# Move expert-weight centring from VectorE to ScalarE and reorder the input and weight loads on the sync queue

A Trainium2 kernel in raw Bass, reviewed for correctness before it was run.

## The reference

~~~python
import numpy as np
import jax
import jax.numpy as jnp
def _softmax(x, axis=-1):
    return jax.nn.softmax(x, axis=axis)
def _gelu(x):
    return jax.nn.gelu(x, approximate=True)
def _silu(x):
    return jax.nn.silu(x)
def _sigmoid(x):
    return jax.nn.sigmoid(x)
def _layernorm(x, axis=-1, eps=1e-05):
    m = jnp.mean(x, axis=axis, keepdims=True)
    v = jnp.var(x, axis=axis, keepdims=True)
    return (x - m) / jnp.sqrt(v + eps)
def _scatter_add(tgt, idx, src, axis=0):
    return tgt.at[idx].add(src)
def _segment_sum(src, seg, n):
    return jax.ops.segment_sum(src, seg, n)
kernel_name = 'mk_metaformer_d1_conv_nchw256_r4_142b62'
def setup_inputs(seed: int=0):
    np.random.seed(seed)
    _w = jnp.asarray
    def _rec_inputs():
        import jax
        import jax.numpy as jnp
        _gk = jax.random.key(seed)
        x = -0.0003929 + 0.9999 * jax.random.normal(jax.random.fold_in(_gk, 1), (16, 64, 32, 32), jnp.float32)
        return x
    x = _rec_inputs()
    def _L0_conv_setup():
        import jax, jax.numpy as jnp
        import numpy as np
        from jax import lax
        DN = ('NCHW', 'OHWI', 'NCHW')
        key = jax.random.key(seed)
        k1, k2 = jax.random.split(key)
        N, C_IN, H, W, C_OUT, K = (16, 64, 32, 32, 64, 3)
        x = jax.random.normal(k1, (N, C_IN, H, W), dtype=jnp.float32)
        stdv = 1.0 / np.sqrt(C_IN * K * K)
        weight = jax.random.uniform(k2, (C_OUT, K, K, C_IN), dtype=jnp.float32, minval=-stdv, maxval=stdv)
        return {'x': x, 'weight': weight}
    _L0_conv_all = _L0_conv_setup()
    _L0_conv_in = {k: v for k, v in _L0_conv_all.items() if k in ('weight',)}
    del _L0_conv_all
    def _L0_ffn_setup():
        import math
        import jax, jax.numpy as jnp
        import numpy as np
        CAPACITY_FACTOR = 1.25
        TOP_K = 2
        LN_EPS = 1e-05
        def _layer_norm(x, gamma, beta):
            mu = jnp.mean(x, axis=-1, keepdims=True)
            var = jnp.var(x, axis=-1, keepdims=True)
            return (x - mu) * jax.lax.rsqrt(var + LN_EPS) * gamma + beta
        key = jax.random.key(seed)
        ks = jax.random.split(key, 4)
        B, S, D, F, E = (8, 1024, 64, 128, 8)
        x = jax.random.normal(ks[0], (B, S, D), dtype=jnp.float32)
        Wr = jax.random.normal(ks[1], (D, E), dtype=jnp.float32) / np.sqrt(D)
        br = jnp.zeros((E,), jnp.float32)
        W1 = jax.random.normal(ks[2], (E, D, F), dtype=jnp.float32) / np.sqrt(D)
        b1 = jnp.zeros((E, F), jnp.float32)
        W2 = jax.random.normal(ks[3], (E, F, D), dtype=jnp.float32) / np.sqrt(F)
        b2 = jnp.zeros((E, D), jnp.float32)
        gamma = jnp.ones((D,), jnp.float32)
        beta = jnp.zeros((D,), jnp.float32)
        return {'x': x, 'Wr': Wr, 'br': br, 'W1': W1, 'b1': b1, 'W2': W2, 'b2': b2, 'gamma': gamma, 'beta': beta}
    _L0_ffn_all = _L0_ffn_setup()
    _L0_ffn_in = {k: v for k, v in _L0_ffn_all.items() if k in ('Wr', 'br', 'W1', 'b1', 'W2', 'b2', 'gamma', 'beta')}
    del _L0_ffn_all
    return {'x': x, 'L0_conv_weight': _L0_conv_in['weight'], 'L0_ffn_Wr': _L0_ffn_in['Wr'], 'L0_ffn_br': _L0_ffn_in['br'], 'L0_ffn_W1': _L0_ffn_in['W1'], 'L0_ffn_b1': _L0_ffn_in['b1'], 'L0_ffn_W2': _L0_ffn_in['W2'], 'L0_ffn_b2': _L0_ffn_in['b2'], 'L0_ffn_gamma': _L0_ffn_in['gamma'], 'L0_ffn_beta': _L0_ffn_in['beta']}
def reference(x, L0_conv_weight, L0_ffn_Wr, L0_ffn_br, L0_ffn_W1, L0_ffn_b1, L0_ffn_W2, L0_ffn_b2, L0_ffn_gamma, L0_ffn_beta):
    import jax
    import jax.numpy as jnp
    def _L0_conv_ref(x, weight):
        import jax, jax.numpy as jnp
        import numpy as np
        from jax import lax
        DN = ('NCHW', 'OHWI', 'NCHW')
        xb = jnp.sign(x)
        wb = jnp.sign(weight)
        conv_sum = lax.conv_general_dilated(xb, wb, window_strides=(1, 1), padding=[(1, 1), (1, 1)], dimension_numbers=DN)
        xpad = jnp.pad(xb, ((0, 0), (0, 0), (0, 0), (1, 1)))
        xprod = xpad[..., :-2] * xpad[..., 1:-1] * xpad[..., 2:]
        wprod = jnp.prod(wb, axis=2)[:, :, None, :]
        conv_prod = lax.conv_general_dilated(xprod, wprod, window_strides=(1, 1), padding=[(1, 1), (0, 0)], dimension_numbers=DN)
        return 0.5 * (conv_sum - conv_prod)
    def _L0_ffn_ref(x, Wr, br, W1, b1, W2, b2, gamma, beta):
        import math
        import jax, jax.numpy as jnp
        import numpy as np
        CAPACITY_FACTOR = 1.25
        TOP_K = 2
        LN_EPS = 1e-05
        def _layer_norm(x, gamma, beta):
            mu = jnp.mean(x, axis=-1, keepdims=True)
            var = jnp.var(x, axis=-1, keepdims=True)
            return (x - mu) * jax.lax.rsqrt(var + LN_EPS) * gamma + beta
        B, S, D = x.shape
        E = Wr.shape[1]
        N = B * S
        K = TOP_K
        logits = jnp.mean(x, axis=1) @ Wr + br
        routing_weights = jax.nn.softmax(logits, axis=-1)
        capacity = float(math.ceil(N * CAPACITY_FACTOR / E))
        expected_loads = routing_weights.sum(axis=0) * (N / B)
        scale = jnp.where(expected_loads > capacity, capacity / expected_loads, 1.0)
        routing_weights = jax.nn.softmax(routing_weights * scale, axis=-1)
        rw_tok = jnp.broadcast_to(routing_weights[:, None, :], (B, S, E)).reshape(N, E)
        top_w, top_i = jax.lax.top_k(rw_tok, K)
        top_w = jax.nn.softmax(top_w, axis=-1)
        xf = x.reshape(N, D)
        h = jax.nn.gelu(jnp.einsum('nd,edf->enf', xf, W1) + b1[:, None, :], approximate=False)
        y = jnp.einsum('enf,efd->end', h, W2) + b2[:, None, :]
        w_dense = jnp.zeros((N, E), x.dtype).at[jnp.arange(N)[:, None], top_i].add(top_w)
        out = jnp.einsum('ne,end->nd', w_dense, y).reshape(B, S, D)
        out = _layer_norm(out + x, gamma, beta)
        return out
    def _gn(v, G=32, eps=1e-05):
        B_, C_, H_, W_ = v.shape
        g = v.reshape(B_, G, C_ // G, H_, W_)
        m = jnp.mean(g, axis=(2, 3, 4), keepdims=True)
        s = jnp.var(g, axis=(2, 3, 4), keepdims=True)
        return ((g - m) / jnp.sqrt(s + eps)).reshape(v.shape)
    def _ln_c(v, eps=1e-06):
        m = jnp.mean(v, axis=1, keepdims=True)
        s = jnp.var(v, axis=1, keepdims=True)
        return (v - m) / jnp.sqrt(s + eps)
    def _ln_t(v, eps=1e-05):
        m = jnp.mean(v, axis=-1, keepdims=True)
        s = jnp.var(v, axis=-1, keepdims=True)
        return (v - m) / jnp.sqrt(s + eps)
    def _to_tokens(v):
        B_, C_, H_, W_ = v.shape
        return v.reshape(B_, C_, H_ * W_).transpose(0, 2, 1)
    def _from_tokens(t, like):
        B_, C_, H_, W_ = like.shape
        return t.transpose(0, 2, 1).reshape(B_, C_, H_, W_)
    x = x + _L0_conv_ref(_ln_c(x), L0_conv_weight)
    t = _to_tokens(x)
    t = t + _L0_ffn_ref(_ln_t(t), L0_ffn_Wr, L0_ffn_br, L0_ffn_W1, L0_ffn_b1, L0_ffn_W2, L0_ffn_b2, L0_ffn_gamma, L0_ffn_beta)
    x = _from_tokens(t, x)
    return x
_drawn_inputs = setup_inputs
def setup_inputs(seed=0):
    import zlib
    import numpy as np
    out = dict(_drawn_inputs(seed))
    spreads = {'L0_ffn_br': (0.0, 0.1),
     'L0_ffn_b1': (0.0, 0.8),
     'L0_ffn_b2': (0.0, 0.8),
     'L0_ffn_gamma': (1.0, 0.6),
     'L0_ffn_beta': (0.0, 0.8)}
    factors = {'L0_ffn_Wr': 8.0}
    for name, (base, spread) in spreads.items():
        noise = np.random.default_rng([zlib.crc32(name.encode()), seed]).standard_normal(out[name].shape)
        drawn = base * np.exp(spread * noise) if base else spread * noise
        out[name] = jnp.asarray(drawn.astype(out[name].dtype))
    for name, factor in factors.items():
        out[name] = (out[name] * factor).astype(out[name].dtype)
    return out
~~~

## The kernel before

This version passed the check below.

Parts that the change does not touch are left out, as marked.

~~~python
from contextlib import ExitStack
import numpy as np
import concourse.bass as bass
from concourse import mybir
N_IMG, CH, H, W = 16, 64, 32, 32
TOK = H * W
PAIRS = N_IMG // 2
EXPERTS, FFN = 8, 128
HALF = TOK // 2
ROWS_HALF = H // 2
PW = W + 2
PADDED = (H + 2) * PW
REGIONS = 2 * PADDED
QUARTER = TOK // 4
EPS_LN = 1e-5
CAPACITY = float(-(-N_IMG * TOK * 5 // (4 * EXPERTS)))
RSTD_SCALE = 128.0
C_CENTER, C_SUM, C_IOTA8, C_PART, C_EYE, C_ONES = 0, 128, 160, 168, 169, 185
C_LOAD = C_ONES + 128
C_ID32 = C_LOAD + 16
C32 = C_ID32 + 128
C_NEGMEAN, C_SPREAD, C_ID16 = 0, 128, 640
C16 = C_ID16 + 64
GROUP = [(0, 1), (2, 3), (4, 5), (6, 7)]
GROUPS = len(GROUP)
GROUP += [(PAIRS + p,) for p in range(PAIRS)]
GROUP_OF = {n: g for g, members in enumerate(GROUP) for n in members}
SQ_SLOTS = 3
SQ_HALVES = (PAIRS - 1, 2 * PAIRS - 1)
SPREAD_BANK = (5, 5, 5, 0, 5, 2, 5, 2)
ASIDE = 3
DVE_EDGES = 3
FILL_START, FILL_CONV, FILL_SPREAD, FILL_ROUTE, FILL_LAST = 7, 4, (17, 3), (8, 3, 6, 1), (6, 12)
MAGIC = float(0x5F3759DF)
ZERO_OF = [0, 1, 1, 1, 2, 2, 2, 2]
# ... lines 36 to 59 left out
def metaformer(nc, x, conv_w, Wr, br, W1, b1, W2, b2, gamma, beta, const32, const16, out):
    F32, F16, I32, F8 = mybir.dt.float32, mybir.dt.float16, mybir.dt.int32, mybir.dt.float8e4
    ALU, ACT, AX = mybir.AluOpType, mybir.ActivationFunctionType, mybir.AxisListType
    LO, HI = slice(0, 64), slice(64, 128)
    IMG = (LO, HI)
    x_pairs = x.rearrange("(q b) c h w -> q (b c) (h w)", b=2)
    out_pairs = out.rearrange("(q b) c h w -> q (b c) (h w)", b=2)
    with ExitStack() as ctx:
        def sb(name, shape, dt=F32):
            return ctx.enter_context(nc.sbuf_tensor(name, shape, dt))
        def sem(name):
            return ctx.enter_context(nc.semaphore(name))
        xs = sb("xs", [128, PAIRS, TOK])
        us = sb("us", [128, PAIRS, TOK])
        conv16 = sb("conv16", [128, PAIRS, TOK], F16)
# ... lines 75 to 85 left out
        rstd_t = sb("rstd_t", [128, 2, HALF], F16)
        c32 = sb("c32", [128, C32])
        c16 = sb("c16", [128, C16], F16)
        cw = sb("cw", [64, 3, 3, 64])
        cws = sb("cws", [64, 3, 3, 64], F16)
        cwp = sb("cwp", [64, 3, 64], F16)
        cwo = sb("cwo", [64, 2, 3, 2, 2, 64], F16)
        cwT = sb("cwT", [128, 2, 3, 2, 64], F16)
        w1f = sb("w1f", [128, EXPERTS, FFN])
        w1sel = sb("w1sel", [128, 2, PAIRS, FFN])
        w2f = sb("w2f", [128, EXPERTS, CH])
        w2m = sb("w2m", [128, EXPERTS])
        w2sel = sb("w2sel", [128, 2, 2, PAIRS, CH])
        b1f = sb("b1f", [EXPERTS, FFN])
        b2f = sb("b2f", [EXPERTS, CH])
        b2m = sb("b2m", [EXPERTS, 1])
        wr = sb("wr", [128, EXPERTS])
        brs = sb("brs", [N_IMG, EXPERTS])
        gam = sb("gam", [128, 1])
        bet = sb("bet", [128, 1])
        warm = sb("warm", [128, 1])
        usum = sb("usum", [128, PAIRS])
        ublk = sb("ublk", [128, 2, PAIRS])
        logit, expo, weight = (sb(n, [N_IMG, 2, EXPERTS]) for n in ("logit", "expo", "weight"))
        relief = sb("relief", [N_IMG, EXPERTS])
        neg_top = sb("neg_top", [N_IMG, 2])
        total = sb("total", [N_IMG, 3])
        inverse = sb("inverse", [N_IMG, 3])
        top8 = sb("top8", [N_IMG, 8])
        top8_at = sb("top8_at", [N_IMG, 8], mybir.dt.uint32)
        top_shifted = sb("top_shifted", [N_IMG, 2])
        top_exp = sb("top_exp", [N_IMG, 2])
        diag = sb("diag", [N_IMG, 2, 2, N_IMG])
        picks = sb("picks", [128, 2, N_IMG])
        offs = sb("offs", [1, 2, 32], I32)
        hot = sb("hot", [EXPERTS, 32])
        wden = sb("wden", [EXPERTS, 2, N_IMG])
        b1sel = sb("b1sel", [128, 32])
        b2sel = sb("b2sel", [128, PAIRS])
        ps = ctx.enter_context(nc.psum_tensor("ps", [128, 8, 512], F32))
# ... lines 126 to 136 left out
        def out_spread_ps(p, h):
            return ps[:, 4 + 3 * (1 - h), :] if p < PAIRS - 2 else ps[:, 2 * (PAIRS - 1 - p) + h, :]
        s_x0 = [sem(f"x_half_loaded{h}") for h in range(2)]
        s_x = [sem(f"x_loaded{p}") for p in range(PAIRS)]
        s_c32 = sem("const32_loaded")
        s_c16c = sem("const16_loaded")
        s_id32 = sem("identity_loaded")
        s_cw = sem("conv_weights_loaded")
        s_w1 = sem("w1_loaded")
        s_w2 = sem("w2_loaded")
        s_w = sem("weights_loaded")
        s_zero = sem("zeroed")
        s_zero_v = sem("rstd_columns_zeroed")
# ... lines 150 to 202 left out
        def rows_of(p, region, h=None, shift=0):
            r0, r1 = (0, H) if h is None else (h * ROWS_HALF, (h + 1) * ROWS_HALF)
            grid = padded(signs[:, p, region * PADDED:(region + 1) * PADDED])
            return grid[:, 1 + r0:1 + r1, 1 + shift:1 + shift + W], edge[:, p % 2, r0:r1, :]
        def edge_product(engine, p, h=None):
            left, products = rows_of(p, 0, h, -1)
            right, _ = rows_of(p, 0, h, 1)
            return engine.tensor_tensor(out=products, in0=left, in1=right, op=ALU.mult)
        def sign_product(engine, p, h=None):
            middle, edges = rows_of(p, 0, h)
            products, _ = rows_of(p, 1, h)
            return engine.tensor_tensor(out=products, in0=edges, in1=middle, op=ALU.mult, saturate=False)
        @block.sync
        def _(sp):
            for h in range(2):
                at = slice(h * HALF, (h + 1) * HALF)
                sp.dma_start(xs[:, 0, at], x_pairs[0][:, at]).then_inc(s_x0[h], 16)
            for p in range(1, 4):
                sp.dma_start(xs[:, p, :], x_pairs[p]).then_inc(s_x[p], 16)
            def load_weights(p):
                if p == 1:
                    for b in range(2):
                        sp.dma_start(w1f[IMG[b], :, :], W1.rearrange("e d f -> d e f")).then_inc(s_w1, 16)
                elif p == 2:
                    sp.dma_start(w2f[:], W2.rearrange("e f d -> f e d")).then_inc(s_w2, 16)
                    sp.dma_start(b2f[:], b2).then_inc(s_w2, 16)
                elif p == 3:
                    sp.dma_start(c32[:, C_ID32:C32], const32[:, C_ID32:C32]).then_inc(s_id32, 16)
                    sp.dma_start(b1f[:], b1).then_inc(s_w, 16)
                    sp.dma_start(brs[:], br.rearrange("(o e) -> o e", o=1).broadcast_to([N_IMG, EXPERTS]))\
                        .then_inc(s_w, 16)
                elif p in (4, 5):
                    b = IMG[p - 4]
                    sp.dma_start(wr[b, :], Wr).then_inc(s_w, 16)
                    sp.dma_start(gam[b, :], gamma.rearrange("(d o) -> d o", o=1)).then_inc(s_w, 16)
                    sp.dma_start(bet[b, :], beta.rearrange("(d o) -> d o", o=1)).then_inc(s_w, 16)
            def stack_signs(p, b):
                shifted = signs[IMG[b], p, 1:PADDED].rearrange("q (o n) -> q o n", o=1)\
                    .broadcast_to([64, 2, PADDED - 1])
                dst = stack[IMG[1 - b], p % 3, b, :].rearrange("q (o n) -> q o n", o=2)[:, :, 0:PADDED - 1]
                sp.dma_start(dst, shifted).then_inc(s_stack[p % 3], 16)
            def stack_own(p, b, regions):
                at = slice(PADDED * regions[0], PADDED * (regions[-1] + 1))
                sp.dma_start(stack[IMG[b], p % 3, b, at], signs[IMG[b], p, at]).then_inc(s_stack[p % 3], 16)
            def stack_pair(p):
                if p == 0:
                    sp.wait_ge(s_sign0, 2)
                    for b in range(2):
                        stack_signs(0, b)
                        stack_own(0, b, (0,))
                    sp.wait_ge(s_prod0, 2)
                    for b in range(2):
                        stack_own(0, b, (1,))
                    return
                sp.wait_ge(s_prod, p)
                if p >= 3:
                    sp.wait_ge(s_conv, 2 * (p - 2))
                for b in range(2):
                    stack_own(p, b, (0, 1))
                    stack_signs(p, b)
            for p in range(PAIRS):
                stack_pair(p)
                if p + 4 < PAIRS:
                    sp.dma_start(xs[:, p + 4, :], x_pairs[p + 4]).then_inc(s_x[p + 4], 16)
                load_weights(p)
            def select_w1(p):
                for k in range(2):
                    for b in range(2):
                        col = k * 16 + b * PAIRS + p
                        e = sp.value_load(offs[0:1, 1, col:col + 1], min_val=0, max_val=(EXPERTS - 1) * CH)
                        sp.dma_start(w1sel[IMG[b], k, p, :],
                                     W1.rearrange("e d f -> (e d) f")[bass.ds(e, CH), :]).then_inc(s_w1s[p], 16)
            sp.wait_ge(s_route["offsets"], 2)
            for p in range(1, PAIRS):
                select_w1(p)
            for p in range(PAIRS - 2):
                sp.wait_ge(s_o, p + 1)
                sp.dma_start(out_pairs[p], xs[:, p, :]).then_inc(s_out, 16)
            def store_half(p, h):
                at = slice(h * HALF, (h + 1) * HALF)
                sp.dma_start(out_pairs[p][:, at], xs[:, p, at]).then_inc(s_out, 16)
            sp.wait_ge(s_o_act, 1)
            store_half(PAIRS - 2, 0)
            sp.wait_ge(s_o_act, 2)
            store_half(PAIRS - 2, 1)
            sp.wait_ge(s_o, PAIRS - 2 + 1)
            store_half(PAIRS - 1, 1)
            sp.wait_ge(s_o_act, 3)
            store_half(PAIRS - 1, 0)
            sp.wait_ge(s_out, 16 * (PAIRS + 2))
        @block.tensor
        def _(pe):
            def centre(p, h):
                if p == 0:
                    pe.wait_ge(s_x0[h], 16)
                elif h == 0:
                    pe.wait_ge(s_x[p], 16)
                if p == 0 and h == 0:
                    pe.wait_ge(s_c32, 16)
                if p == 3 and h == 1:
                    pe.wait_ge(s_cw_done, 1)
                elif h == 0 and p in (2, 4):
                    pe.wait_ge(s_keep, p - 1)
                elif h == 0 and p > 4:
                    pe.wait_ge(s_keep, p)
                nc.tensor.matmul(cen_ps[p][h], c32[:, C_CENTER:C_CENTER + 128],
                                 xs[:, p, h * HALF:(h + 1) * HALF], start=True, stop=True).then_inc(s_cen, 1)
            def turn_conv_weights():
                pe.wait_ge(s_cw_ord, 6)
# ... lines 312 to 321 left out
            def convolve(p, halves=(0, 1)):
                if 0 in halves:
                    pe.wait_ge(s_stack[p % 3], 64 * (p // 3 + 1) + (32 if p % 3 == 0 else 0))
                if p == 0:
                    pe.wait_ge(s_cw_done, 1)
# ... lines 327 to 437 left out
            pe.wait_ge(s_ublk, 3)
            pe.wait_ge(s_w, 16 * 8)
            nc.tensor.matmul(early_ps[0:N_IMG, 0:8], ublk[:].rearrange("q b n -> q (b n)"), wr[:],
                             start=True, stop=True).then_inc(s_route_pe, 1)
            fill(FILL_ROUTE[1], 0)
            pe.wait_ge(s_route["weights1"], 1)
            nc.tensor.matmul(early_ps[0:N_IMG, 8:16], c32[0:N_IMG, C_LOAD:C_LOAD + N_IMG], weight[:, 0, :],
                             start=True, stop=True).then_inc(s_route_pe, 1)
            fill(FILL_ROUTE[2], 0)
            def picks_everywhere(i):
                pe.wait_ge(s_route["diagonals"], 2 - i)
                nc.tensor.matmul(picks_ps[i], c32[0:N_IMG, C_ONES:C_ONES + 128],
                                 diag[:, i, :, :].rearrange("q k n -> q (k n)"), start=True,
                                 stop=True).then_inc(s_route_pe, 1)
            picks_everywhere(1)
            fill(FILL_ROUTE[3], 0)
            def chosen_b1():
                pe.wait_ge(s_route["hot"], 1)
                nc.tensor.matmul(b1_ps, b1f[:], hot[:], start=True, stop=True).then_inc(s_route_pe, 1)
            def chosen_b2():
                pe.wait_ge(s_route["dense"], 2)
                for b in range(2):
                    mm = nc.tensor.matmul(b2_ps[IMG[b], :], b2f[:], wden[:, 0, b * PAIRS:(b + 1) * PAIRS],
                                          start=True, stop=True)
                mm.then_inc(s_route_pe, 1)
            def up(p, k):
                n = 2 * p + k
                if p == 0:
                    pe.wait_ge(s_w1s_act, 2 * k + 2)
                elif k == 0:
                    pe.wait_ge(s_w1s[p], 64)
                for h in range(2):
                    if n >= 1:
                        pe.wait_ge(s_gelu, 4 * (n - 1) + 2 * h + 2)
                    for b in range(2):
                        mm = nc.tensor.matmul(hid_ps[b][:, h, :], w1sel[IMG[b], k, p, :],
                                              us[IMG[b], p, h * HALF:(h + 1) * HALF], start=True, stop=True)
                    mm.then_inc(s_up, 1)
            def down(p, k, halves=(0, 1)):
# ... lines 477 to 480 left out
                for h in halves:
                    pe.wait_ge(s_gelu, 4 * (2 * p + k) + 2 * h + 2)
                    for b in range(2):
                        mm = nc.tensor.matmul(y_ps[IMG[b], h, :], w2sel[:, k, b, p, :],
                                              hid[:, k, b, h * HALF:(h + 1) * HALF],
                                              start=(k == 0), stop=(k == 1), skip_group_check=True)
# ... lines 487 to 502 left out
            def add_input(p, h):
                if (p, h) == (PAIRS - 2, 0):
                    pe.wait_ge(s_id32, 16)
                    pe.wait_ge(s_z, PAIRS + 1)
                pe.wait_ge(s_beta, p - (PAIRS - 2) + 1)
# ... lines 508 to 547 left out
        def _(act):
            act.dma_start(c32[:, 0:C_ID32], const32[:, 0:C_ID32]).then_inc(s_c32, 16)
            act.dma_start(cw[:], conv_w).then_inc(s_cw, 16)
            act.dma_start(c16[:], const16).then_inc(s_c16c, 16)
            act.wait_ge(s_cw, 16)
            nc.scalar.activation(cws[:], cw[:], ACT.Sign).then_inc(s_cw_sign, 1)
            def centred_parts(p):
# ... lines 555 to 559 left out
            def signs_of(p):
                act.wait_ge(s_zero, 1 + ZERO_OF[p])
                grid = padded(signs[:, p, 0:PADDED])[:, 1:1 + H, 1:1 + W]
                if p == 0:
                    for h in range(2):
                        act.wait_ge(s_cen, h + 1)
                        nc.scalar.activation(grid[:, h * ROWS_HALF:(h + 1) * ROWS_HALF, :],
                                             cen_ps[p][h].rearrange("q (r c) -> q r c", c=W), ACT.Sign,
                                             saturate=False).then_inc(s_sign0, 1)
                else:
                    act.wait_ge(s_cen, 2 * p + 2)
                    for rows, cols, centred in centred_parts(p):
                        sign = nc.scalar.activation(grid[:, rows, :], centred.rearrange("q (r c) -> q r c", c=W),
                                                    ACT.Sign, saturate=False)
                    sign.then_inc(s_sign, 1)
                for rows, cols, centred in centred_parts(p):
                    keep = nc.scalar.activation(us[:, p, cols], centred, ACT.Copy)
                keep.then_inc(s_keep, 1)
            def keep_conv(p, halves=(0, 1)):
                for h in halves:
                    act.wait_ge(s_conv, 2 * p + h + 1)
                    nc.scalar.activation(conv16[:, p, h * HALF:(h + 1) * HALF], conv_ps[p][:, h, :],
                                         ACT.Copy).then_inc(s_c16, 1)
            def square(n, h=None):
                if n < PAIRS:
                    act.wait_ge(s_xc, 2 * n + 2 - (h == 0))
                else:
                    act.wait_ge(s_z, n - PAIRS + (h or 0) + 1)
                if n >= SQ_SLOTS and not h:
                    act.wait_ge(s_var, GROUP_OF[n - SQ_SLOTS] + 1)
                at = slice(0, TOK) if h is None else slice(h * HALF, (h + 1) * HALF)
                nc.scalar.activation(sq[:, n % SQ_SLOTS, at], us[:, n % PAIRS, at], ACT.Square).then_inc(s_sq, 1)
            def keep_deviation():
                act.wait_ge(s_sp, ASIDE + 1)
                act.wait_ge(s_prod, PAIRS - 1)
                nc.scalar.activation(dev, spread_ps[ASIDE].rearrange("q h n -> q (h n)"), ACT.Copy)\
                    .then_inc(s_dev, 1)
            for p in range(4):
# ... lines 598 to 608 left out
            keep_conv(3)
            signs_of(7)
            for p in (4, 5):
                square(p - 1)
                keep_conv(p)
            square(5)
            keep_conv(6, (0,))
            keep_deviation()
            keep_conv(6, (1,))
            keep_conv(7)
            square(6)
            for h in range(2):
                square(7, h)
            act.wait_ge(s_u_pool, 1)
            nc.scalar.activation(dev, us[:, ASIDE, :], ACT.Copy, accum_out=usum[:, ASIDE:ASIDE + 1]).then_inc(s_usum, 1)
            for n, (source, result, shift) in enumerate(((logit[:, 0, :], expo[:, 0, :], neg_top[:, 0:1]),
                                                         (logit[:, 1, :], expo[:, 1, :], neg_top[:, 1:2]),
                                                         (top_shifted[:], top_exp[:], 0.0))):
                act.wait_ge(s_route[f"shift{n + 1}"], 1)
                nc.scalar.activation(result, source, ACT.Exp, bias=shift,
                                     accum_out=total[:, n:n + 1]).then_inc(s_route_act, 1)
            nc.scalar.activation(warm[:], c32[:, C_ONES:C_ONES + 1], ACT.Gelu)
            act.wait_ge(s_w1, 32)
            act.wait_ge(s_route["offsets"], 1)
            for k in range(2):
                for b in range(2):
                    col = k * 16 + b * PAIRS
                    e = act.value_load(offs[0:1, 0, col:col + 1], min_val=0, max_val=(EXPERTS - 1) * FFN)
                    nc.scalar.activation(w1sel[IMG[b], k, 0, :],
                                         w1f[:].rearrange("q e f -> q (e f)")[IMG[b], bass.ds(e, FFN)],
                                         ACT.Copy).then_inc(s_w1s_act, 1)
            def gelu(p, k, h):
                for b in range(2):
                    act.wait_ge(s_up, 2 * (2 * p + k) + h + 1)
                    if p == 0 and k == 0 and h == 0:
                        act.wait_ge(s_route["biases"], 1)
                    if p >= 1:
                        act.wait_ge(s_down, 4 * (p - 1) + 2 * k + h + 1)
                    col = k * 16 + b * PAIRS + p
                    nc.scalar.activation(hid[:, k, b, h * HALF:(h + 1) * HALF], hid_ps[b][:, h, :], ACT.Gelu,
                                         bias=b1sel[:, col:col + 1]).then_inc(s_gelu, 1)
            for p in range(PAIRS):
                gelu(p, 0, 0)
# ... lines 652 to 656 left out
                if p >= PAIRS - 2:
                    act.wait_ge(s_res[p], 16)
                    nc.scalar.activation(xs[:, p, :], xs[:, p, :], ACT.Identity, bias=bet[:]).then_inc(s_beta, 1)
            for h in range(2):
                square(2 * PAIRS - 1, h)
            for n, (p, h) in enumerate(((PAIRS - 2, 0), (PAIRS - 2, 1), (PAIRS - 1, 0))):
                act.wait_ge(s_sum, n + 1)
                nc.scalar.activation(xs[:, p, h * HALF:(h + 1) * HALF], sum_ps[p, h], ACT.Copy).then_inc(s_o_act, 1)
        @block.gpsimd
        def _(pool):
# ... lines 667 to 671 left out
            def product(p):
                if p > DVE_EDGES:
                    pool.wait_ge(s_sign, p)
                    pool.wait_ge(s_prod, p - 2)
                    edge_product(nc.gpsimd, p).then_inc(s_edge, 1)
                pool.wait_ge(s_edge, p + 2)
                sign_product(nc.gpsimd, p).then_inc(s_prod, 1)
            def keep_residual(p):
                pool.wait_ge(s_c16, 2 * p + 2)
                pool.dma_start(xs[:, p, :], conv16[:, p, :], accum_op=ALU.add).then_inc(s_res[p], 16)
            pool.wait_ge(s_zero, 3)
            for p in range(1, PAIRS):
                product(p)
            pool.wait_ge(s_dev, 1)
            nc.gpsimd.tensor_tensor(out=us[:, ASIDE, :], in0=us[:, ASIDE, :], in1=dev,
                                    op=ALU.mult).then_inc(s_u_pool, 1)
            table = w2f[:].rearrange("q e d -> q (e d)")
            def select_w2(p):
                for k in range(2):
                    for b in range(2):
                        col = k * 16 + b * PAIRS + p
                        e = pool.value_load(offs[0:1, 1, col:col + 1], min_val=0, max_val=(EXPERTS - 1) * CH)
                        nc.gpsimd.tensor_tensor(out=w2sel[:, k, b, p, :], in0=table[:, bass.ds(e, CH)],
                                                in1=picks[:, k, b * PAIRS + p:b * PAIRS + p + 1].broadcast_to([128, CH]),
                                                op=ALU.mult).then_inc(s_w2s, 1)
            pool.wait_ge(s_route["offsets"], 2)
            pool.wait_ge(s_route["picks"], 1)
            pool.wait_ge(s_w2c, 4)
            for p in range(PAIRS):
                select_w2(p)
                keep_residual(p)
        @block.vector
        def _(dve):
            nc.vector.memset(zeros[:], 0.0).then_inc(s_zero_v, 1)
            nc.vector.memset(rstd_s[:], 0.0).then_inc(s_zero_v, 1)
            nc.vector.memset(ublk[:], 0.0).then_inc(s_ublk, 1)
            def edges(p):
                dve.wait_ge(s_sign, p)
                if p == 2:
                    dve.wait_ge(s_prod0, 2)
                elif p > 2:
                    dve.wait_ge(s_prod, p - 2)
                edge_product(nc.vector, p).then_inc(s_edge, 1)
            def order_conv_weights():
                dve.wait_ge(s_cw_sign, 1)
                nc.vector.tensor_tensor(out=cwp[:], in0=cws[:, :, 0, :], in1=cws[:, :, 1, :], op=ALU.mult).then_inc(s_cw_prep, 1)
                dve.wait_ge(s_cw_prep, 1)
                nc.vector.scalar_tensor_tensor(out=cwo[:, 0, :, 1, 0, :], in0=cwp[:], scalar=-0.5, in1=cws[:, :, 2, :],
                                               op0=ALU.mult, op1=ALU.mult).then_inc(s_cw_ord, 1)
                nc.vector.scalar_tensor_tensor(out=cwo[:, 1, :, 1, 1, :], in0=cwp[:], scalar=-0.5, in1=cws[:, :, 2, :],
                                               op0=ALU.mult, op1=ALU.mult).then_inc(s_cw_ord, 1)
                nc.vector.tensor_scalar(cwo[:, 0, :, 0, :, :], cws[:, :, 0:2, :], 0.5, None, ALU.mult).then_inc(s_cw_ord, 1)
                for t in range(2):
                    i = nc.vector.tensor_scalar(cwo[:, 1, :, 0, t, :], cws[:, :, 1 - t, :], 0.5, None, ALU.mult)
                    if t == 1:
                        i.then_inc(s_cw_ord, 1)
                nc.vector.tensor_scalar(cwo[:, 0, :, 1, 1, :], cws[:, :, 2, :], 0.5, None, ALU.mult).then_inc(s_cw_ord, 1)
                nc.vector.tensor_scalar(cwo[:, 1, :, 1, 0, :], cws[:, :, 2, :], 0.5, None, ALU.mult).then_inc(s_cw_ord, 1)
            def expert_weights():
                dve.wait_ge(s_w2, 32)
                nc.vector.tensor_reduce(w2m[:], w2f[:], AX.X, ALU.add).then_inc(s_w2c, 1)
                nc.vector.tensor_reduce(b2m[:], b2f[:], AX.X, ALU.add).then_inc(s_w2c, 1)
                dve.wait_ge(s_w2c, 2)
                mean = w2m[:].rearrange("q (e o) -> q e o", o=1).broadcast_to([128, EXPERTS, CH])
                nc.vector.scalar_tensor_tensor(out=w2f[:], in0=mean, scalar=-1.0 / CH, in1=w2f[:],
                                               op0=ALU.mult, op1=ALU.add).then_inc(s_w2c, 1)
                nc.vector.scalar_tensor_tensor(out=b2f[:], in0=b2m[:].broadcast_to([EXPERTS, CH]), scalar=-1.0 / CH,
                                               in1=b2f[:], op0=ALU.mult, op1=ALU.add).then_inc(s_w2c, 1)
            steps = [0]
            def step(i):
                steps[0] += 1
                i.then_inc(s_newton, 1)
                dve.wait_ge(s_newton, steps[0])
            def views(g):
                return (stat[:, i, 0:8 * len(GROUP[g]), :] for i in range(4))
            def estimate(g):
                V, run = nc.vector, len(GROUP[g]) * QUARTER
                v, y, a, b = views(g)
                dve.wait_ge(s_var, g + 1)
                V.transpose(var_t[:, 0:run], var_ps[:, 0:run]).then_inc(s_vt, 1)
                dve.wait_ge(s_vt, g + 1)
                step(V.tensor_scalar(v, var_t[:, 0:run].rearrange("q (a c) -> q a c", c=32)[:, :, 0:2],
                                     RSTD_SCALE ** -2, EPS_LN * RSTD_SCALE ** -2, ALU.mult, ALU.add))
                step(V.tensor_scalar(y.bitcast(I32), v.bitcast(I32), -0.5, MAGIC, ALU.mult, ALU.add))
                step(V.tensor_tensor(out=a, in0=y, in1=y, op=ALU.mult))
                step(V.tensor_tensor(out=a, in0=a, in1=v, op=ALU.mult))
                step(V.tensor_scalar(b, a, 0.375, -1.25, ALU.mult, ALU.add))
                step(V.tensor_tensor(out=b, in0=b, in1=a, op=ALU.mult))
                step(V.scalar_tensor_tensor(out=y, in0=b, scalar=1.875, in1=y, op0=ALU.add, op1=ALU.mult))
            def refine(g):
                V, n = nc.vector, 8 * len(GROUP[g])
                v, y, a, b = views(g)
                step(V.tensor_tensor(out=a, in0=y, in1=y, op=ALU.mult))
                step(V.scalar_tensor_tensor(out=a, in0=a, scalar=-0.5, in1=v, op0=ALU.mult, op1=ALU.mult))
                if g == 0:
                    dve.wait_ge(s_zero_v, 2)
                V.scalar_tensor_tensor(out=rstd_s[:, 0:n, 0:2], in0=a, scalar=1.5, in1=y, op0=ALU.add,
                                       op1=ALU.mult).then_inc(s_high, 1)
                step(V.scalar_tensor_tensor(out=b, in0=a, scalar=1.5, in1=y, op0=ALU.add, op1=ALU.mult))
                dve.wait_ge(s_high, g + 1)
                step(V.tensor_tensor(out=rstd_s[:, 0:n, 2:4], in0=b, in1=rstd_s[:, 0:n, 0:2], op=ALU.subtract))
                if 2 <= g <= GROUPS + 1:
                    dve.wait_ge(s_sp, GROUP[g - 2][-1] + 1)
                elif g > GROUPS + 1:
                    dve.wait_ge(s_sp2, 2 * (g - 1 - GROUPS))
                V.transpose(rstd_t[:, g % 2, 0:32 * n],
# ... lines 778 to 781 left out
            def residual(p):
                for h in range(2):
                    half = us[:, p, h * HALF:(h + 1) * HALF]
                    dve.wait_ge(s_cc, 2 * p + h + 1)
                    nc.vector.tensor_tensor(out=half, in0=half, in1=conv_ps[p][:, h, :], op=ALU.add).then_inc(s_xc, 1)
            def tokens(p):
                dve.wait_ge(s_sp, p + 1)
                nc.vector.scalar_tensor_tensor(out=us[:, p, :], in0=us[:, p, :], scalar=1.0,
                                               in1=spread_ps[p].rearrange("q h n -> q (h n)"), op0=ALU.mult, op1=ALU.mult,
                                               accum_out=usum[:, p:p + 1]).then_inc(s_u, 1)
            order_conv_weights()
            for h in range(2):
                dve.wait_ge(s_sign0, h + 1)
                edge_product(nc.vector, 0, h).then_inc(s_edge, 1)
                dve.wait_ge(s_edge, h + 1)
                sign_product(nc.vector, 0, h).then_inc(s_prod0, 1)
            dve.wait_ge(s_cw_tr, 1)
            nc.vector.tensor_copy(cwT[:].rearrange("q b r t o -> q (b r t o)"),
                                  early_ps[:, 0:384].bitcast(F16)).then_inc(s_cw_done, 1)
            for p in range(1, DVE_EDGES + 1):
                edges(p)
            for p in range(4):
                residual(p)
                if p == 1:
                    expert_weights()
                elif p == 2:
                    inverse_deviations(0)
            tokens(0)
            tokens(1)
            residual(4)
            estimate(1)
            residual(5)
            refine(1)
            estimate(2)
            tokens(2)
            residual(6)
            refine(2)
            residual(7)
            tokens(4)
            inverse_deviations(3)
            for p in range(5, PAIRS):
# ... lines 823 to 825 left out
            dve.wait_ge(s_ublk, 1)
            nc.vector.tensor_copy(ublk[LO, 0, :], usum[LO, :]).then_inc(s_ublk, 1)
            nc.vector.tensor_copy(ublk[HI, 1, :], usum[HI, :]).then_inc(s_ublk, 1)
            V = nc.vector
            def then(name, i, value=1):
# ... lines 831 to 833 left out
            then("logits", V.scalar_tensor_tensor(out=logit[:, 0, :], in0=early_ps[0:16, 0:8], scalar=1.0 / TOK,
                                                  in1=brs[:], op0=ALU.mult, op1=ALU.add))
            V.tensor_reduce(neg_top[:, 0:1], logit[:, 0, :], AX.X, ALU.max, negate=True).then_inc(s_route["shift1"], 1)
            dve.wait_ge(s_route_act, 1)
            then("inverse", V.reciprocal(inverse[:, 0:1], total[:, 0:1]), 1)
# ... lines 839 to 842 left out
            then("scaled", V.scalar_tensor_tensor(out=logit[:, 1, :], in0=relief[:], scalar=1.0, in1=weight[:, 0, :],
                                                  op0=ALU.min, op1=ALU.mult))
            V.tensor_reduce(neg_top[:, 1:2], logit[:, 1, :], AX.X, ALU.max, negate=True).then_inc(s_route["shift2"], 1)
            dve.wait_ge(s_route_act, 2)
            V.max(top8[:], expo[:, 1, :]).then_inc(s_route["top"], 1)
# ... lines 848 to 853 left out
            dve.wait_ge(s_route["top"], 2)
            eye = c32[0:16, C_EYE:C_EYE + 16].rearrange("q (o n) -> q o n", o=1).broadcast_to([16, 2, 16])
            V.tensor_tensor(out=diag[:, 1, :, :], in0=eye,
                            in1=top8_at[:, 0:2].rearrange("q (k o) -> q k o", o=1).broadcast_to([16, 2, 16]),
# ... lines 858 to 881 left out
            def mixture(p, h=None):
                at = slice(0, TOK) if h is None else slice(h * HALF, (h + 1) * HALF)
                dve.wait_ge(s_down, 4 * p + 4 - (h == 0))
                nc.vector.scalar_tensor_tensor(out=us[:, p, at], in0=y_ps.rearrange("q h n -> q (h n)")[:, at],
                                               scalar=b2sel[:, p:p + 1], in1=us[:, p, at],
                                               op0=ALU.add, op1=ALU.add).then_inc(s_z, 1)
            def normalise(p, h):
                dve.wait_ge(s_sp2, 2 * p + h + 1)
# ... lines 890 to 893 left out
            def output(p, h=None):
# ... lines 895 to 897 left out
                if p < last:
                    nc.vector.scalar_tensor_tensor(out=xs[:, p, at], in0=us[:, p, at], scalar=bet[:],
                                                   in1=xs[:, p, at], op0=ALU.add, op1=ALU.add).then_inc(s_o, 1)
                else:
                    dve.wait_ge(s_beta, 2)
                    nc.vector.tensor_tensor(out=xs[:, p, at], in0=us[:, p, at], in1=xs[:, p, at],
                                            op=ALU.add).then_inc(s_o, 1)
            for p in range(PAIRS):
                if p >= 1:
# ... lines 907 to 924 left out
_INS = ["x", "L0_conv_weight", "L0_ffn_Wr", "L0_ffn_br", "L0_ffn_W1", "L0_ffn_b1", "L0_ffn_W2", "L0_ffn_b2",
        "L0_ffn_gamma", "L0_ffn_beta"]
def kernel(**inputs):
# ... lines 928 to 933 left out
    for name, a in [(n, np.ascontiguousarray(inputs[n])) for n in _INS] + [("const32", c32), ("const16", c16)]:
        arrays[f"in_{name}"] = a
        args.append(nc.dram_tensor(f"in_{name}", a.shape, _mybir.dt.from_np(a.dtype), kind="ExternalInput").ap())
    args.append(nc.dram_tensor("out_0", (N_IMG, CH, H, W), _mybir.dt.float32, kind="ExternalOutput").ap())
# ... lines 938 to 940 left out
~~~

## The change

The change takes the mean-centring of the expert output weights `w2f` and biases `b2f` off the busy VectorE stream. ScalarE does it instead, just before the routing softmaxes: Copy activations with `scale=-1.0 / CH` and `accum_out` produce the negative means, and Identity activations add them back as a per-partition bias. The sync queue now issues the remaining image pairs of `x` during the first three stack steps and moves the weight loads to steps 4 to 7, so that data needed early arrives first. The consumers of the centred weights wait on the new `s_w2c` count.

~~~diff
--- before.py
+++ after.py
@@ -98,8 +98,10 @@
         w2sel = sb("w2sel", [128, 2, 2, PAIRS, CH])
         b1f = sb("b1f", [EXPERTS, FFN])
         b2f = sb("b2f", [EXPERTS, CH])
         b2m = sb("b2m", [EXPERTS, 1])
+        w2j = sb("w2j", [128, CH])
+        b2j = sb("b2j", [EXPERTS, CH])
         wr = sb("wr", [128, EXPERTS])
         brs = sb("brs", [N_IMG, EXPERTS])
         gam = sb("gam", [128, 1])
         bet = sb("bet", [128, 1])
@@ -218,25 +220,28 @@
                 at = slice(h * HALF, (h + 1) * HALF)
                 sp.dma_start(xs[:, 0, at], x_pairs[0][:, at]).then_inc(s_x0[h], 16)
             for p in range(1, 4):
                 sp.dma_start(xs[:, p, :], x_pairs[p]).then_inc(s_x[p], 16)
+            def load_x(p):
+                sp.dma_start(xs[:, p, :], x_pairs[p]).then_inc(s_x[p], 16)
             def load_weights(p):
-                if p == 1:
+                if p == 4:
                     for b in range(2):
                         sp.dma_start(w1f[IMG[b], :, :], W1.rearrange("e d f -> d e f")).then_inc(s_w1, 16)
-                elif p == 2:
+                elif p == 5:
                     sp.dma_start(w2f[:], W2.rearrange("e f d -> f e d")).then_inc(s_w2, 16)
                     sp.dma_start(b2f[:], b2).then_inc(s_w2, 16)
-                elif p == 3:
-                    sp.dma_start(c32[:, C_ID32:C32], const32[:, C_ID32:C32]).then_inc(s_id32, 16)
-                    sp.dma_start(b1f[:], b1).then_inc(s_w, 16)
-                    sp.dma_start(brs[:], br.rearrange("(o e) -> o e", o=1).broadcast_to([N_IMG, EXPERTS]))\
-                        .then_inc(s_w, 16)
-                elif p in (4, 5):
-                    b = IMG[p - 4]
+                elif p in (6, 7):
+                    b = IMG[p - 6]
                     sp.dma_start(wr[b, :], Wr).then_inc(s_w, 16)
                     sp.dma_start(gam[b, :], gamma.rearrange("(d o) -> d o", o=1)).then_inc(s_w, 16)
                     sp.dma_start(bet[b, :], beta.rearrange("(d o) -> d o", o=1)).then_inc(s_w, 16)
+                    if p == 6:
+                        sp.dma_start(b1f[:], b1).then_inc(s_w, 16)
+                        sp.dma_start(brs[:], br.rearrange("(o e) -> o e", o=1).broadcast_to([N_IMG, EXPERTS]))\
+                            .then_inc(s_w, 16)
+                    else:
+                        sp.dma_start(c32[:, C_ID32:C32], const32[:, C_ID32:C32]).then_inc(s_id32, 16)
             def stack_signs(p, b):
                 shifted = signs[IMG[b], p, 1:PADDED].rearrange("q (o n) -> q o n", o=1)\
                     .broadcast_to([64, 2, PADDED - 1])
                 dst = stack[IMG[1 - b], p % 3, b, :].rearrange("q (o n) -> q o n", o=2)[:, :, 0:PADDED - 1]
@@ -261,10 +266,10 @@
                     stack_own(p, b, (0, 1))
                     stack_signs(p, b)
             for p in range(PAIRS):
                 stack_pair(p)
-                if p + 4 < PAIRS:
-                    sp.dma_start(xs[:, p + 4, :], x_pairs[p + 4]).then_inc(s_x[p + 4], 16)
+                for q in ((4, 5), (6,), (7,))[p] if p < 3 else ():
+                    load_x(q)
                 load_weights(p)
             def select_w1(p):
                 for k in range(2):
                     for b in range(2):
@@ -454,8 +459,9 @@
             def chosen_b1():
                 pe.wait_ge(s_route["hot"], 1)
                 nc.tensor.matmul(b1_ps, b1f[:], hot[:], start=True, stop=True).then_inc(s_route_pe, 1)
             def chosen_b2():
+                pe.wait_ge(s_w2c, 2 * (EXPERTS + 1))
                 pe.wait_ge(s_route["dense"], 2)
                 for b in range(2):
                     mm = nc.tensor.matmul(b2_ps[IMG[b], :], b2f[:], wden[:, 0, b * PAIRS:(b + 1) * PAIRS],
                                           start=True, stop=True)
@@ -620,8 +626,20 @@
             for h in range(2):
                 square(7, h)
             act.wait_ge(s_u_pool, 1)
             nc.scalar.activation(dev, us[:, ASIDE, :], ACT.Copy, accum_out=usum[:, ASIDE:ASIDE + 1]).then_inc(s_usum, 1)
+            def centre_expert_weights():
+                act.wait_ge(s_w2, 32)
+                for e in range(EXPERTS):
+                    nc.scalar.activation(w2j[:], w2f[:, e, :], ACT.Copy, scale=-1.0 / CH,
+                                         accum_out=w2m[:, e:e + 1]).then_inc(s_w2c, 1)
+                nc.scalar.activation(b2j[:], b2f[:], ACT.Copy, scale=-1.0 / CH, accum_out=b2m[:]).then_inc(s_w2c, 1)
+                act.wait_ge(s_w2c, EXPERTS + 1)
+                for e in range(EXPERTS):
+                    nc.scalar.activation(w2f[:, e, :], w2f[:, e, :], ACT.Identity,
+                                         bias=w2m[:, e:e + 1]).then_inc(s_w2c, 1)
+                nc.scalar.activation(b2f[:], b2f[:], ACT.Identity, bias=b2m[:]).then_inc(s_w2c, 1)
+            centre_expert_weights()
             for n, (source, result, shift) in enumerate(((logit[:, 0, :], expo[:, 0, :], neg_top[:, 0:1]),
                                                          (logit[:, 1, :], expo[:, 1, :], neg_top[:, 1:2]),
                                                          (top_shifted[:], top_exp[:], 0.0))):
                 act.wait_ge(s_route[f"shift{n + 1}"], 1)
@@ -695,9 +713,9 @@
                                                 in1=picks[:, k, b * PAIRS + p:b * PAIRS + p + 1].broadcast_to([128, CH]),
                                                 op=ALU.mult).then_inc(s_w2s, 1)
             pool.wait_ge(s_route["offsets"], 2)
             pool.wait_ge(s_route["picks"], 1)
-            pool.wait_ge(s_w2c, 4)
+            pool.wait_ge(s_w2c, 2 * (EXPERTS + 1))
             for p in range(PAIRS):
                 select_w2(p)
                 keep_residual(p)
         @block.vector
@@ -726,18 +744,8 @@
                     if t == 1:
                         i.then_inc(s_cw_ord, 1)
                 nc.vector.tensor_scalar(cwo[:, 0, :, 1, 1, :], cws[:, :, 2, :], 0.5, None, ALU.mult).then_inc(s_cw_ord, 1)
                 nc.vector.tensor_scalar(cwo[:, 1, :, 1, 0, :], cws[:, :, 2, :], 0.5, None, ALU.mult).then_inc(s_cw_ord, 1)
-            def expert_weights():
-                dve.wait_ge(s_w2, 32)
-                nc.vector.tensor_reduce(w2m[:], w2f[:], AX.X, ALU.add).then_inc(s_w2c, 1)
-                nc.vector.tensor_reduce(b2m[:], b2f[:], AX.X, ALU.add).then_inc(s_w2c, 1)
-                dve.wait_ge(s_w2c, 2)
-                mean = w2m[:].rearrange("q (e o) -> q e o", o=1).broadcast_to([128, EXPERTS, CH])
-                nc.vector.scalar_tensor_tensor(out=w2f[:], in0=mean, scalar=-1.0 / CH, in1=w2f[:],
-                                               op0=ALU.mult, op1=ALU.add).then_inc(s_w2c, 1)
-                nc.vector.scalar_tensor_tensor(out=b2f[:], in0=b2m[:].broadcast_to([EXPERTS, CH]), scalar=-1.0 / CH,
-                                               in1=b2f[:], op0=ALU.mult, op1=ALU.add).then_inc(s_w2c, 1)
             steps = [0]
             def step(i):
                 steps[0] += 1
                 i.then_inc(s_newton, 1)
@@ -801,11 +809,9 @@
             for p in range(1, DVE_EDGES + 1):
                 edges(p)
             for p in range(4):
                 residual(p)
-                if p == 1:
-                    expert_weights()
-                elif p == 2:
+                if p == 2:
                     inverse_deviations(0)
             tokens(0)
             tokens(1)
             residual(4)
~~~

## The check

The check is the build for the chip, then a run in the instruction-level simulator with its race detector on. The run must end, and the outputs must be finite and agree with the reference within bounds. The ways it can end:

A. it passes
B. a data race: two accesses to the same memory (SBUF, PSUM or DRAM) that nothing orders, a PSUM bank conflict among them
C. a semaphore race: a wait that different increments can meet, or an increment or clear that is not ordered with a wait and can change what the wait sees
D. deadlock or hang: instructions wait on each other for ever, whether the build finds the cycle, the simulator stops, or the run times out
E. NaN or inf turns up in an output or on the way
F. wrong values: finite, but they differ from the reference by more than the check allows
G. a read of memory that was never written or still holds another tile's data, or an access out of bounds
H. the build refuses the kernel: no space, an operand or instruction that the hardware rules do not allow, or a check of the builder such as low-precision accumulation
I. the chip stops the program with an error

## The review, before the run

**Centring count.** `centre_expert_weights` increments `s_w2c` 8 + 1 times for the sums and 8 + 1 times for the additions, 18 in all, every one from ScalarE. ScalarE waits for `EXPERTS + 1` = 9 before reading `w2m` and `b2m`. That covers the same-engine read after write, and the in-place overwrite of `w2f` and `b2f` after the summing reads. Pool and `chosen_b2` wait for `2 * (EXPERTS + 1)` = 18. One engine increments in order, so each threshold can be met in only one way.

**Readers of the centred weights.** Pool reads `w2f` through `table` in `select_w2`, after `pool.wait_ge(s_w2c, 2 * (EXPERTS + 1))`. TensorE reads `b2f` only in `chosen_b2`. The old order came through VectorE's "dense" signal. That signal no longer covers `b2f` directly, and the added `pe.wait_ge(s_w2c, ...)` replaces it.

**Load before centring.** `act.wait_ge(s_w2, 32)` needs both DMAs of step 5, and each adds 16.

**Least trusted place.** Eight consecutive activations write the same `w2j[:]` with no wait between them, which is a write after write on one engine. Nothing ever reads `w2j`, and the `accum_out` columns `w2m[:, e:e + 1]` are disjoint.

Elsewhere the kernel is strict. VectorE waits for `s_ublk` before overwriting its own memset, and `edges(2)` waits for `s_prod0` before overwriting what VectorE itself read. A detector that requires completion before any second write would object to `w2j`.

Other code points the other way. Loops in `order_conv_weights` and `signs_of` signal only on the last of several instructions, so in-order completion on an engine is already relied on. TensorE also accumulates into one `y_ps` region with no wait on its own earlier matmuls. Two writes by one in-order engine land in program order, so this is probably accepted, but no quoted line proves it.

**Semaphore totals on the loads.**
- `s_w`: steps 6 and 7 give 3 each, plus `b1f` and `brs` at step 6, which makes 8 DMAs. That matches `pe.wait_ge(s_w, 16 * 8)`, and a full-count wait does not depend on order.
- `s_w1`: still two DMAs against `act.wait_ge(s_w1, 32)`.
- `s_id32`: one DMA, waited for only in `add_input`, near the end.
- `s_x[4..7]`: `((4, 5), (6,), (7,))[p] if p < 3 else ()` issues each pair exactly once. `xs` has a separate slice per pair, so earlier loads overwrite nothing.

**Deadlock.** The last weight load follows `stack_pair(7)`, which needs `s_prod` 7 and `s_conv` 10. ScalarE reaches the `s_w2` wait only after every `signs_of`, `keep_conv` and the squares up to 7. The load at step 5 needs only `s_prod` 5 and `s_conv` 6. The `s_w` wait on TensorE sits at routing, after the convolutions. SP blocks on `s_route["offsets"]` only after all loads are issued. No cycle appears.

**VectorE stream.** Only `expert_weights()` is removed. The branch becomes `if p == 2: inverse_deviations(0)`, with the same order otherwise.

**Numerics.** The sum of `-w/64` over 64 columns is the negative mean, and the scale is a power of two. Identity with that bias gives `w - mean`, as before. The Trainium skill's page "ScalarE: Activation LUTs" gives `func(scale * in + bias)` with an accumulator output. `accum_out` is already used on `total` with no visible clearing, so overwriting rather than adding is expected. If Copy ignored its scale the values would be wrong, but that is unlikely.

**Shapes and space.** `w2j` is [128, 64] and `b2j` is [8, 64], equal to their inputs. `bias=b2m[:]` has 8 partitions, matching `b2f`. The two tiles cost 512 bytes per partition. The visible tensors plus plausible hidden ones come to roughly 190 KiB against about 208 KiB usable.

**Uninitialised reads.** `w2m` and `b2m` are fully written before use, and `w2j` and `b2j` are never read.

Chances: A 71%, B 17%, C 2%, D 2%, E 1%, F 3%, G 1%, H 3%, I 0%.

Forecast: A

## The result

The version failed with a data race.

~~~text
RaceCondition: Single-core race (core 0)
WRITE(w2j) without proper synchronization with prior op WRITE(w2j) which is Activation instruction #51, but this WRITE is only synchronized with Activation instructions through #46.
Prior Instruction I-1430 : ACT Activation wait:S[w2_loaded]>=32 out=[dt.float32@w2j_set:[[64, 128], [1, 64]], dt.float32@w2m_set:[[8, 128], [1, 1]]] in=[dt.float32@w2f_set:[[512, 128], [1, 64]], 0, -0.015625, 0] func=ActivationFunctionType.Copy  update:S[w2_steps]++1
Current Instruction I-1431 : ACT Activation out=[dt.float32@w2j_set:[[64, 128], [1, 64]], dt.float32@w2m_set+1:[[8, 128], [1, 1]]] in=[dt.float32@w2f_set+64:[[512, 128], [1, 64]], 0, -0.015625, 0] func=ActivationFunctionType.Copy  update:S[w2_steps]++1
~~~

## The repair

A later version passed the same check. Against the failing version:

~~~diff
--- before.py
+++ after.py
@@ -93,19 +93,19 @@
         cwT = sb("cwT", [128, 2, 3, 2, 64], F16)
         w1f = sb("w1f", [128, EXPERTS, FFN])
         w1sel = sb("w1sel", [128, 2, PAIRS, FFN])
         w2f = sb("w2f", [128, EXPERTS, CH])
         w2m = sb("w2m", [128, EXPERTS])
         w2sel = sb("w2sel", [128, 2, 2, PAIRS, CH])
         b1f = sb("b1f", [EXPERTS, FFN])
         b2f = sb("b2f", [EXPERTS, CH])
         b2m = sb("b2m", [EXPERTS, 1])
-        w2j = sb("w2j", [128, CH])
+        w2j = sb("w2j", [128, EXPERTS, CH])
         b2j = sb("b2j", [EXPERTS, CH])
         wr = sb("wr", [128, EXPERTS])
         brs = sb("brs", [N_IMG, EXPERTS])
         gam = sb("gam", [128, 1])
         bet = sb("bet", [128, 1])
         warm = sb("warm", [128, 1])
         usum = sb("usum", [128, PAIRS])
         ublk = sb("ublk", [128, 2, PAIRS])
         logit, expo, weight = (sb(n, [N_IMG, 2, EXPERTS]) for n in ("logit", "expo", "weight"))
@@ -624,19 +624,19 @@
             keep_conv(7)
             square(6)
             for h in range(2):
                 square(7, h)
             act.wait_ge(s_u_pool, 1)
             nc.scalar.activation(dev, us[:, ASIDE, :], ACT.Copy, accum_out=usum[:, ASIDE:ASIDE + 1]).then_inc(s_usum, 1)
             def centre_expert_weights():
                 act.wait_ge(s_w2, 32)
                 for e in range(EXPERTS):
-                    nc.scalar.activation(w2j[:], w2f[:, e, :], ACT.Copy, scale=-1.0 / CH,
+                    nc.scalar.activation(w2j[:, e, :], w2f[:, e, :], ACT.Copy, scale=-1.0 / CH,
                                          accum_out=w2m[:, e:e + 1]).then_inc(s_w2c, 1)
                 nc.scalar.activation(b2j[:], b2f[:], ACT.Copy, scale=-1.0 / CH, accum_out=b2m[:]).then_inc(s_w2c, 1)
                 act.wait_ge(s_w2c, EXPERTS + 1)
                 for e in range(EXPERTS):
                     nc.scalar.activation(w2f[:, e, :], w2f[:, e, :], ACT.Identity,
                                          bias=w2m[:, e:e + 1]).then_inc(s_w2c, 1)
                 nc.scalar.activation(b2f[:], b2f[:], ACT.Identity, bias=b2m[:]).then_inc(s_w2c, 1)
             centre_expert_weights()
             for n, (source, result, shift) in enumerate(((logit[:, 0, :], expo[:, 0, :], neg_top[:, 0:1]),
~~~

## Which parts matter

Each of these was run through the same check:

- only the part of the repair at lines 102 to 102 (from `w2j = sb("w2j", [128, CH])`) of the failing version: was refused by the build ("AssertionError: activation free size mismatch: AP[0] has 512 elements per partition, AP[1] has 64 elements per partition /   line 944, in kernel: metaformer(nc, *args) /   line 553, in metaformer: @block.scalar")
- only the part of the repair at lines 633 to 633 (from `nc.scalar.activation(w2j[:], w2f[:, e, :], ACT.Copy, scale=-1.0 / CH,`) of the failing version: was refused by the build ("IndexError: too many indices for AP: access pattern is 2-dimensional, but 3 were indexed /   line 944, in kernel: metaformer(nc, *args) /   line 553, in metaformer: @block.scalar")

## Why

**Cause.** `w2j` was one tile of 64 columns, `w2j = sb("w2j", [128, CH])`. Every trip of the first loop in `centre_expert_weights` wrote all of it:

`nc.scalar.activation(w2j[:], w2f[:, e, :], ACT.Copy, scale=-1.0 / CH,`

The full-size result is not wanted. Only `accum_out=w2m[:, e:e + 1]` is. The instruction still has a main output, so eight activations wrote the same bytes.

Each trip ends with `.then_inc(s_w2c, 1)`, but inside the loop nothing waits for that count. ScalarE's first wait on it is `act.wait_ge(s_w2c, EXPERTS + 1)`, after all nine sums.

**How the message comes about.** The prior instruction carries `wait:S[w2_loaded]>=32`, writes `w2m_set` at its start and reads `w2f_set` at its start, so it is trip e = 0. The current instruction writes `w2m_set+1` and reads `w2f_set+64`, so it is trip e = 1.

Both list the same output pattern, `dt.float32@w2j_set:[[64, 128], [1, 64]]`, with no offset. The overlap is complete. The first write is "Activation instruction #51", and the waits seen so far prove completion only "through #46". Two instructions following each other on ScalarE did not count as ordering their writes, and no wait stood between them.

The `w2m` columns are disjoint and are not the subject. The `b2j` write happens once, so it has no partner.

**The repair.** It has two lines: the tile becomes `w2j = sb("w2j", [128, EXPERTS, CH])`, and trip `e` writes `w2j[:, e, :]`. Each sum then has its own 64 columns, and no byte of `w2j` is written twice. This removes the overlap itself and leaves nothing for the checker to order. The cost is 2048 bytes per partition in place of 256.

The runs of the parts show that both lines are needed, but only as a matter of shape. The larger tile alone was refused with "activation free size mismatch: AP[0] has 512 elements per partition, AP[1] has 64 elements per partition". The index alone was refused with "too many indices for AP". Neither reached the race detector.

**What has nothing to do with it.** The repair leaves the moved loads, the thresholds of 18 on `s_w2c`, the in-place Identity activations and the `b2j` sum as they were. The repaired version passed with all of them.

**Not settled.** The report stops at the first pair. Trips 2 to 7 repeat the pattern, so they would presumably be reported too (not run). Keeping the small tile and waiting on `s_w2c` before each rewrite should also satisfy the detector, at the price of a stall per trip (not run). Counted back from #51 over the printed activations, #46 would be the second half of `keep_conv(7)`, if each activation takes one number; the tool's numbering is not shown.

## On a chip

Probably only the checker objects: no line reads `w2j`, so whichever write landed last could not change an output, and the `w2m` columns that are read are disjoint and waited for. This rests on the code; no run on a chip is shown, and the stale same-engine data that the Trainium skill's page "VectorE: DVE Perf Modes" reports comes from a read after a write, not a write after a write.

## The review in hindsight

The review named the right place and the right rule, gave B 17%, and still chose A. The step that went wrong is: "Two writes by one in-order engine land in program order, so this is probably accepted, but no quoted line proves it."

Its three supports do not show an unguarded ScalarE rewrite of the same bytes. In `order_conv_weights` the instructions write different slices of `cwo`, and signalling on the last one of a loop concerns completion order. The row slices in `signs_of` come from `centred_parts`, whose body is left out. The `y_ps` matmuls do write the same bytes again, but by accumulation on another engine.

The printed lines that do show a same-engine rewrite on VectorE or ScalarE carry a wait. VectorE clears `rstd_s` with a memset and later writes it only after `dve.wait_ge(s_zero_v, 2)`. The same holds for `ublk` and `dve.wait_ge(s_ublk, 1)`, which the review cited itself. On ScalarE, `dev` is rewritten only after `act.wait_ge(s_u_pool, 1)`, and that wait follows, through Pool and `s_dev`, from the earlier `dev` write. Sorting the examples into disjoint writes and true rewrites would have put the weight on B.

The remaining checks (semaphore totals, load order, numerics, space) agree with the repaired version passing.

## What to carry to other kernels

In a kernel with hand-placed semaphores, a discarded output is still a write: when a loop calls an instruction for its `accum_out`, check where the main result goes on each trip. This race detector did not take consecutive issue on one engine as ordering two writes to the same bytes. Give each trip its own slice of the scratch tile, changing shape and index together. When judging whether same-engine order is accepted, look at places where the existing code rewrites the same bytes on that kind of engine, and see whether a wait stands there.
